# A change to a kernel

A Trainium2 kernel in raw Bass. Each change is traced through the code before it is run; then its result is given, and at the end why.

## The inputs

From the reference program:

~~~python
kernel_name = 'mk_flamingo_gated_d1_seqx_r8_c8f56e'
~~~

The reference program's inputs, by name, type and shape:

~~~text
x: float32 [4, 512, 128]
ctx_1024: float32 [4, 77, 128]
g_xattn: float32 [1]
g_ffn: float32 [1]
L0_xattn_Wq: float32 [128, 128]
L0_xattn_bq: float32 [128]
L0_xattn_Wk: float32 [128, 128]
L0_xattn_bk: float32 [128]
L0_xattn_Wv: float32 [128, 128]
L0_xattn_bv: float32 [128]
L0_xattn_Wo: float32 [128, 128]
L0_xattn_bo: float32 [128]
L0_ffn_Wqkv: float32 [6, 128, 3072]
L0_ffn_q_scale: float32 [6, 64]
L0_ffn_k_scale: float32 [6, 64]
L0_ffn_Wo: float32 [6, 1024, 128]
L0_ffn_ln_g: float32 [6, 128]
L0_ffn_ln_b: float32 [6, 128]
L0_ffn_W1: float32 [6, 128, 682]
L0_ffn_b1: float32 [6, 682]
L0_ffn_W2: float32 [6, 341, 128]
L0_ffn_b2: float32 [6, 128]
~~~

## The kernel

This version passes the check below. Parts that the changes do not touch are left out, as marked.

~~~python
from contextlib import ExitStack
import numpy as np
import concourse.bass as bass
from concourse import mybir
F32 = mybir.dt.float32
BF16 = mybir.dt.bfloat16
ALU = mybir.AluOpType
ACT = mybir.ActivationFunctionType
AX = mybir.AxisListType
P = 128
B, N, C = 4, 512, 128
CTX = 77
DEPTH, HEADS, DH, WIN = 6, 16, 64, 32
INNER = HEADS * DH
DFF = 341
TPG = N // P
GROUPS = DEPTH * B
HALVES = 2
UPG = TPG * HALVES
UNITS = GROUPS * UPG
HU = HEADS // HALVES
HP = HU // 2
UW = HU * DH
NW = P // WIN
BLK = [(0, 128), (128, 128), (256, DFF - 256)]
KO = INNER // P
LN_EPS = 1e-5
NORM_MIN = 1e-12
LN_SHIFT = 2.0 ** 16
SLOTS = UNITS + 22
RINGS = 3
HALF = N // 2
VS = 6
def constants():
    f = np.float32
    half = np.arange(0, DH, 2, dtype=f)
# ... lines 37 to 44 left out
    both = lambda a, b: np.concatenate([a, b], 1)
# ... lines 46 to 54 left out
    first = seen & ((np.arange(P)[:, None] >= WIN) | (j >= WIN))
    mask = np.where(np.stack([first, seen], 1), f(0.0), f(-3.0e38)).astype(f)
    return np.ascontiguousarray(rope), ident, np.ascontiguousarray(mask)
def build(nc, x_in, ctx_in, g_xattn, g_ffn, Wq, bq, Wk, bk, Wv, bv, Wo_x, bo, Wqkv, q_scale, k_scale,
          Wo, ln_g, ln_b, W1, b1, W2, b2, rope_in, mats_in, mask_in, out):
    ctx = ExitStack()
    with ctx:
        def sb(name, shape, dt=F32):
            return ctx.enter_context(nc.sbuf_tensor(name, shape, dt))
        def sem(name):
            return ctx.enter_context(nc.semaphore(name))
        QK = [ctx.enter_context(nc.psum_tensor(f"qk_bank{i}", [P, 2 * UW], F32)) for i in range(2)]
        SC_BANK = ctx.enter_context(nc.psum_tensor("sc_bank", [P, UW], F32))
        RING = [ctx.enter_context(nc.psum_tensor(f"ring_bank{i}", [P, UW], F32)) for i in range(RINGS)]
# ... lines 69 to 96 left out
        seed = sb("seed", [P, 2, 2 * HU])
        step = sb("step", [P, 2 * HU])
        rn = sb("rn", [P, 2, 2 * HU])
        shift_back = sb("shift_back", [P, 1])
        norm_min = sb("norm_min", [P, 2 * HU])
        qT = sb("qT", [P, 2, HP, P])
        kB = sb("kB", [P, HALVES * HP, 2, WIN + N])
        vs = sb("vs", [P, VS, 2, HP, DH])
        vw = sb("vw", [P, 2, NW, 2, HP * DH])
        pr = sb("pr", [P, 2, UW])
        pT = sb("pT", [P, 2, HP, P])
        o = sb("o", [P, 2, UW])
        oT = sb("oT", [P, KO, N])
        mx = sb("mx", [P, 2, HU])
        rs = sb("rs", [P, 2, HU])
        rr = sb("rr", [P, 2, HU])
        free = vw[:, :, :, :, :].rearrange("p k w h n -> p (k w h n)")
        def take(start, groups, width):
            return free[:, start:start + groups * width].rearrange("p (a c) -> p a c", c=width)
        wx_in, wxT = take(0, 4, C), take(512, 4, C)
        ctx_sb, vx = take(1024, B, C)[0:CTX], take(1536, B, C)[0:CTX]
        ctxT, kxT = take(2048, B, CTX), take(2560, B, CTX)
        bcol = sb("bcol", [P, 2])
        gcol = sb("gcol", [P, 2])
        tg = sb("tg", [P, 2])
        quad = lambda ap, n=C: ap.rearrange("p (t c) -> p t c", c=n)
        flat = lambda ap: ap.rearrange("p k q -> p (k q)")
        lane0 = [oT[:, b, :] for b in range(B)]
# ... lines 125 to 151 left out
        vw_dma = [sem(f"vw_dma{i}") for i in range(2)]
        cst_ready = sem("cst_ready")
        zero_ready = sem("zero_ready")
        cols_zero = sem("cols_zero")
        w1_pad = sem("w1_pad")
        vw_zero = sem("vw_zero")
# ... lines 158 to 194 left out
        b_xT = sem("b_xT")
        xT_ready = sem("xT_ready")
        ring_made = [sem(f"ring_made{i}") for i in range(RINGS)]
        ring_read = [sem(f"ring_read{i}") for i in range(RINGS)]
# ... lines 199 to 208 left out
        q_turned = sem("q_turned")
        k_turned = sem("k_turned")
        q_summed = sem("q_summed")
        k_summed = sem("k_summed")
        sc_open = sem("sc_open")
        mask_done = sem("mask_done")
        score_mm = sem("score_mm")
        max_done = sem("max_done")
        sub_done = sem("sub_done")
        exp_done = sem("exp_done")
        sum_done = sem("sum_done")
        rec_done = sem("rec_done")
        dsq_done = sem("dsq_done")
# ... lines 222 to 227 left out
        past = lambda count: max(count, 0)
        def heads(ap, d=DH):
            return ap.rearrange("p (h d) -> p h d", d=d)
        def spread(ap, n):
            return ap.unsqueeze(2).to_broadcast([P, ap.shape[1], n])
        def place(u):
            g, s = u // UPG, u % UPG
            return g, g // B, g % B, s // HALVES, s % HALVES
        def vw_count(u):
            return 16 * sum(2 * NW + (2 if v % UPG >= HALVES else 0) for v in range(u % 2, u + 1, 2))
        turns = {}
        def made(name, i):
            turn = turns[name, i]
            return ring_made[turn % RINGS], turn // RINGS + 1
        def evicted(name, i):
            turn = turns[name, i]
            return ring_read[turn % RINGS], turn // RINGS + 1
        block = ctx.enter_context(nc.Block())
        @block.tensor
        def _(pe):
            def warm(n):
                for _ in range(n):
                    pe.matmul(ps[5][:, 0:P], mean_w[:, :], mean_w[:, :], start=True, stop=True)
# ... lines 251 to 315 left out
            def turn(name, i):
                turns[name, i] = len(turns)
                return turns[name, i]
            def queries_keys(u):
                if not 0 <= u < UNITS:
                    return
                g, layer, b, t, half = place(u)
                if u % UPG == 0 and layer == 0:
                    pe.wait_ge(xT_ready, 2 * (b + 1))
                if u == 1:
                    pe.wait_ge(xT_ready, 4)
                if u % UPG == 0 and layer > 0:
                    pe.wait_ge(*evicted("down", g - B))
                if u % (UPG * B) == 0:
                    pe.wait_ge(w_dma, 16 * 2 * (1 + B * layer))
                pe.wait_ge(qn_done, past(u - 1))
                tok = xT[:, b, t * P:(t + 1) * P]
                for i in range(2):
                    cut = i * INNER + half * UW
                    mm = pe.matmul(QK[u % 2][:, i * UW:(i + 1) * UW], tok, wqkv[:, layer % 2, cut:cut + UW],
                                   start=True, stop=True)
                mm.then_inc(qk_mm, 1)
            def values(u):
                if not 0 <= u < UNITS:
                    return
                g, layer, b, t, half = place(u)
                i = turn("v", u)
                if u == 0:
                    pe.wait_ge(xT_ready, 2 * B)
                cut = 2 * INNER + half * UW
                pe.wait_ge(ring_read[i % RINGS], i // RINGS)
                pe.matmul(RING[i % RINGS][:, :], xT[:, b, t * P:(t + 1) * P], wqkv[:, layer % 2, cut:cut + UW],
                          start=True, stop=True).then_inc(ring_made[i % RINGS], 1)
            def transpose_q(u):
                if not 0 <= u < UNITS:
                    return
                i = turn("q", u)
                pe.wait_ge(ring_read[i % RINGS], i // RINGS)
                pe.wait_ge(q_summed, u + 1)
                for k in range(HP):
                    mm = pe.transpose(RING[i % RINGS][:, k * P:(k + 1) * P], turned[:, u % 2, 0, k * P:(k + 1) * P],
                                      ident[:, :])
                mm.then_inc(ring_made[i % RINGS], 1)
            def transpose_k(u):
                if not 0 <= u < UNITS:
                    return
                i = turn("k", u)
                pe.wait_ge(ring_read[i % RINGS], i // RINGS)
                pe.wait_ge(k_summed, u + 1)
                for k in range(HP):
                    mm = pe.transpose(RING[i % RINGS][:, k * P:(k + 1) * P], turned[:, u % 2, 2, k * P:(k + 1) * P],
                                      ident[:, :])
                mm.then_inc(ring_made[i % RINGS], 1)
            def scores(u):
                if not 0 <= u < UNITS:
                    return
                g, layer, b, t, half = place(u)
                pe.wait_ge(mask_done, u + 1)
                pe.wait_ge(*evicted("q", u))
                for k in range(HP):
                    for w in range(NW):
                        c0 = P * t + WIN * w
                        mm = pe.matmul(heads(SC_BANK[WIN * w:WIN * (w + 1), k * P:(k + 1) * P]),
                                       qT[:, u % 2, k, WIN * w:WIN * (w + 1)],
                                       kB[:, HP * half + k, :, c0:c0 + 2 * WIN], start=False, stop=True,
                                       tile_position=(0, WIN * w), skip_group_check=True)
                mm.then_inc(score_mm, 1)
            def transpose_p(u):
                if not 0 <= u < UNITS:
                    return
                i = turn("p", u)
                pe.wait_ge(ring_read[i % RINGS], i // RINGS)
                pe.wait_ge(exp_done, u + 1)
                for k in range(HP):
                    mm = pe.transpose(RING[i % RINGS][:, k * P:(k + 1) * P], pr[:, u % 2, k * P:(k + 1) * P], ident[:, :])
                mm.then_inc(ring_made[i % RINGS], 1)
            def attend(u):
                if not 0 <= u < UNITS:
                    return
                i = turn("pv", u)
                pe.wait_ge(vw_dma[u % 2], vw_count(u))
                pe.wait_ge(ring_read[i % RINGS], i // RINGS)
                pe.wait_ge(*evicted("p", u))
                for k in range(HP):
                    for w in range(NW):
                        mm = pe.matmul(heads(RING[i % RINGS][WIN * w:WIN * (w + 1), k * P:(k + 1) * P]),
                                       pT[:, u % 2, k, WIN * w:WIN * (w + 1)],
                                       vw[:, u % 2, w, :, k * DH:(k + 1) * DH], start=True, stop=True,
                                       tile_position=(0, WIN * w))
                mm.then_inc(ring_made[i % RINGS], 1)
            def transpose_o(u):
                if not 0 <= u < UNITS:
                    return
                i = turn("o", u)
                pe.wait_ge(ring_read[i % RINGS], i // RINGS)
                pe.wait_ge(*evicted("pv", u))
                for k in range(HP):
                    mm = pe.transpose(RING[i % RINGS][:, k * P:(k + 1) * P], o[:, u % 2, k * P:(k + 1) * P], ident[:, :])
                mm.then_inc(ring_made[i % RINGS], 1)
            def project_out(g, h):
                if not 0 <= g < GROUPS:
                    return
                layer = g // B
                i = turn(f"y{h}", g)
                pe.wait_ge(ring_read[i % RINGS], i // RINGS)
                pe.wait_ge(*evicted("o", UPG * g + UPG // 2 * (h + 1) - 1))
                for k in range(KO):
                    mm = pe.matmul(RING[i % RINGS][:, 0:HALF], wo[:, layer % 2, k, :], oT[:, k, HALF * h:HALF * (h + 1)],
                                   start=(k == 0), stop=(k == KO - 1))
                mm.then_inc(ring_made[i % RINGS], 1)
            def fold_bias(g):
                if not 0 <= g < GROUPS or g % B > 0:
# ... lines 428 to 440 left out
            def mean(g):
                if not 0 <= g < GROUPS:
                    return
                i = turn("mean", g)
                pe.wait_ge(ring_read[i % RINGS], i // RINGS)
                pe.wait_ge(*evicted("y1", g))
                pe.matmul(RING[i % RINGS][:, :], mean_w[:, :], xT[:, g % B, 0:N],
                          start=True, stop=True).then_inc(ring_made[i % RINGS], 1)
            def variance(g):
                if not 0 <= g < GROUPS:
                    return
                i = turn("var", g)
                pe.wait_ge(ring_read[i % RINGS], i // RINGS)
                pe.wait_ge(dsq_done, g + 1)
                pe.matmul(RING[i % RINGS][:, :], mean_w[:, :], dsq[:, :],
                          start=True, stop=True).then_inc(ring_made[i % RINGS], 1)
            def up(name, j, g, k):
                if not 0 <= g < GROUPS:
                    return
                i = turn(f"{name}{k}", g)
                pe.wait_ge(ring_read[i % RINGS], i // RINGS)
                pe.wait_ge(xn_done, g + 1)
                pe.matmul(RING[i % RINGS][:, :], w1[:, DFF * j + k * P:DFF * j + (k + 1) * P], xnT[:, :],
                          start=True, stop=True).then_inc(ring_made[i % RINGS], 1)
            def down(g):
                if not 0 <= g < GROUPS:
                    return
                i = turn("down", g)
                pe.wait_ge(w2_dma, 16 * 2 * (g // B + 1))
                pe.wait_ge(ring_read[i % RINGS], i // RINGS)
                pe.wait_ge(*evicted("a1", g))
                for k, (r, m) in enumerate(BLK):
                    mm = pe.matmul(RING[i % RINGS][:, :], w2[0:m, k, :], uT[0:m, k, :],
                                   start=(k == 0), stop=(k == len(BLK) - 1))
                mm.then_inc(ring_made[i % RINGS], 1)
            def transpose_out(g):
                if not GROUPS - B <= g < GROUPS:
                    return
                i = turn("out", g)
                pe.wait_ge(ring_read[i % RINGS], i // RINGS)
                pe.wait_ge(*evicted("down", g))
                for t in range(TPG):
                    mm = pe.transpose(RING[i % RINGS][:, t * P:(t + 1) * P], xnT[:, t * P:(t + 1) * P], ident[:, :])
                mm.then_inc(ring_made[i % RINGS], 1)
            for n in range(SLOTS):
                g, s = n // UPG, n % UPG
                queries_keys(n)
                attend(n - 5)
                values(n)
                transpose_o(n - 6)
                scores(n - 3)
                transpose_p(n - 4)
                if s == 0:
                    mean(g - 2)
                if s == 2:
                    fold_bias(g - 2)
                if s == 3:
# ... lines 498 to 519 left out
        def _(act):
            act.wait_ge(wxT_mm, 1)
            act.activation(wxT[:, :, :].rearrange("p a c -> p (a c)"), ps[6][:, :], ACT.Copy).then_inc(wxT_ev, 1)
            act.wait_ge(ctxT_mm, 1)
            act.activation(ctxT[:, :, :].rearrange("p b s -> p (b s)"), ps[7][:, 0:B * CTX], ACT.Copy).then_inc(ctxT_ev, 1)
            act.wait_ge(cst_ready, 3)
            act.wait_ge(mats_dma, 16 * 2)
            for b in range(B):
                act.wait_ge(a_xnT, b + 1)
                act.activation(xnT_x[b], first_bank[b][:, :], ACT.Copy).then_inc(a_xnTev, 1)
                if b == 0:
                    act.wait_ge(small_dma, 16 * 6)
# ... lines 532 to 541 left out
            for b in range(B):
                act.wait_ge(a_pT, b + 1)
                act.activation(pT_x[b][0:CTX, :], second_bank[b][0:CTX, :], ACT.Copy).then_inc(a_pTev, 1)
            for b in range(B):
                act.wait_ge(a_rT, b + 1)
                act.activation(rT_x[b], second_bank[b][:, :], ACT.Copy).then_inc(a_rTev, 1)
            for b in range(B):
                act.wait_ge(b_xT, b + 1)
                act.activation(xT[0:64, b, 0:N], second_bank[b][0:64, :], ACT.Copy).then_inc(xT_ready, 1)
                act.activation(xT[64:C, b, 1:N + 1], second_bank[b][64:C, :], ACT.Copy).then_inc(xT_ready, 1)
            act.preload_act_table_set("natural_log_exp_and_others")
            act.wait_ge(zero_ready, 2)
            def squares(u):
                if not 0 <= u < UNITS:
                    return
                act.wait_ge(ss_done, u)
                act.wait_ge(qk_mm, u + 1)
                act.activation(sq[:, :], QK[u % 2][:, :], ACT.Square).then_inc(sq_done, 1)
            def copy_v(u):
                if not 0 <= u < UNITS:
                    return
                i = turns["v", u]
                if u >= VS - 2:
                    act.wait_ge(vw_dma[u % 2], vw_count(u - VS + 2))
                act.wait_ge(ring_made[i % RINGS], i // RINGS + 1)
                act.activation(vs[:, u % VS], RING[i % RINGS][:, :].rearrange("p (k h d) -> p h k d", h=2, d=DH),
                               ACT.Copy).then_inc(ring_read[i % RINGS], 1)
            def norm_seed(u):
                if not 0 <= u < UNITS:
                    return
                act.wait_ge(ssm_done, u + 1)
                act.activation(lnn[:, u % 2, :], ssm[:, u % 2, :], ACT.Ln, scale=LN_SHIFT).then_inc(ln_done, 1)
                act.wait_ge(ln_done, u + 1)
                act.activation(seed[:, u % 2, :], lnn[:, u % 2, :], ACT.Exp, bias=shift_back[:, 0:1],
                               scale=-0.5).then_inc(seed_done, 1)
            def copy_qT(u):
                if not 0 <= u < UNITS:
                    return
                i = turns["q", u]
                act.wait_ge(score_mm, past(u - 1))
                act.wait_ge(ring_made[i % RINGS], i // RINGS + 1)
                act.activation(flat(qT[:, u % 2]), RING[i % RINGS][:, :], ACT.Copy).then_inc(ring_read[i % RINGS], 1)
            def copy_kB(u):
                if not 0 <= u < UNITS:
                    return
                g, layer, b, t, half = place(u)
                i = turns["k", u]
                act.wait_ge(ring_made[i % RINGS], i // RINGS + 1)
                for h in range(2):
                    ev = act.activation(kB[64 * h:64 * h + 64, HP * half:HP * half + HP, h, WIN + P * t:WIN + P * t + P],
                                        RING[i % RINGS][64 * h:64 * h + 64, :].rearrange("p (k q) -> p k q", q=P), ACT.Copy)
                ev.then_inc(ring_read[i % RINGS], 1)
            def fill_mask(u):
                if not 0 <= u < UNITS:
                    return
                if u == 0:
                    act.wait_ge(sc_open, 1)
                act.wait_ge(sub_done, u)
                act.activation(heads(SC_BANK[:, :]), mask_f[:, min(u % UPG // HALVES, 1), :].unsqueeze(1).to_broadcast(
                    [P, HU, 2 * WIN]), ACT.Copy).then_inc(mask_done, 1)
            def exponentials(u):
                if not 0 <= u < UNITS:
                    return
                act.wait_ge(sub_done, u + 1)
                act.activation(pr[:, u % 2, :], pr[:, u % 2, :], ACT.Exp).then_inc(exp_done, 1)
            def copy_pT(u):
                if not 0 <= u < UNITS:
                    return
                i = turns["p", u]
                if u >= 2:
                    act.wait_ge(*made("pv", u - 2))
                act.wait_ge(ring_made[i % RINGS], i // RINGS + 1)
                act.activation(flat(pT[:, u % 2]), RING[i % RINGS][:, :], ACT.Copy).then_inc(ring_read[i % RINGS], 1)
            def copy_oT(u):
                if not 0 <= u < UNITS:
                    return
                g, layer, b, t, half = place(u)
                i = turns["o", u]
                if g > 0:
                    act.wait_ge(*made(f"y{t // 2}", g - 1))
                act.wait_ge(ring_made[i % RINGS], i // RINGS + 1)
                act.activation(oT[:, HP * half:HP * half + HP, t * P:(t + 1) * P],
                               RING[i % RINGS][:, :].rearrange("p (k q) -> p k q", q=P),
                               ACT.Copy).then_inc(ring_read[i % RINGS], 1)
            def square_d(g):
                if not 0 <= g < GROUPS:
                    return
                act.wait_ge(*evicted("mean", g))
                act.activation(dsq[:, :], dT[:, :], ACT.Square).then_inc(dsq_done, 1)
            def rstd_seed(g):
                if not 0 <= g < GROUPS:
                    return
                act.wait_ge(*evicted("var", g))
                act.activation(rstd[:, :], dsq[:, :], ACT.Ln).then_inc(f_ln, 1)
                act.wait_ge(f_ln, g + 1)
                act.activation(rstd[:, :], rstd[:, :], ACT.Exp, scale=-0.5).then_inc(f_seeded, 1)
                act.wait_ge(f_seeded, g + 1)
                act.activation(xnT[:, :], rstd[:, :], ACT.Square, scale=0.5 ** 0.5).then_inc(f_half, 1)
            def gelu_table(g):
                if 0 <= g < GROUPS:
                    act.preload_act_table(ACT.Gelu)
            def exp_table(g):
                if 0 <= g < GROUPS:
                    act.preload_act_table_set("natural_log_exp_and_others")
            def gelu(g, k):
                if not 0 <= g < GROUPS:
                    return
                i, m = turns[f"gate{k}", g], BLK[k][1]
                act.wait_ge(*evicted("fold", g - g % B))
                act.wait_ge(ring_made[i % RINGS], i // RINGS + 1)
                act.activation(uT[0:m, k, :], RING[i % RINGS][0:m, :], ACT.Gelu,
                               bias=b1f[0:m, g // B % 2, 3 + k:4 + k]).then_inc(ring_read[i % RINGS], 1)
            for n in range(SLOTS):
                g, s = n // UPG, n % UPG
# ... lines 656 to 662 left out
                copy_oT(n - 6)
                squares(n)
                copy_pT(n - 4)
                if s == 3:
                    gelu(g - 2, 0)
                    gelu(g - 2, 2)
                copy_kB(n - 2)
                if s == 2:
                    rstd_seed(g - 2)
                if s == 3:
                    gelu(g - 2, 1)
                fill_mask(n - 2)
                if s == 3:
# ... lines 676 to 678 left out
        def _(dve):
            dve.memset(minus_half[:, :], -0.5).then_inc(cst_ready, 1)
            dve.memset(shift_back[:, :], 0.5 * float(np.log(LN_SHIFT))).then_inc(cst_ready, 1)
            dve.memset(norm_min[:, :], NORM_MIN ** 2)
            dve.memset(mean_w[:, :], 1.0 / C).then_inc(cst_ready, 1)
            dve.memset(xT[64:C, :, 0:1], 0.0)
            dve.memset(kB[:, 0:2, :, :], 0.0).then_inc(zero_ready, 1)
            def statistics(b, src, stat):
                for t in range(TPG):
                    dve.bn_stats(stats_x[b][:, t, :], src(b, t)).then_inc(stat, 1)
                dve.wait_ge(stat, 2 * TPG * b + TPG)
                for t in range(TPG):
                    dve.bn_aggr(mv_x[b][:, t, :], stats_x[b][:, t, :]).then_inc(stat, 1)
            def normalise(b, src, dst, stat, rst, done):
                dve.wait_ge(rst, 2 * b + 2)
                dve.wait_ge(stat, 2 * TPG * b + 2 * TPG)
                for t in range(TPG):
                    dve.tensor_scalar(dst[b][:, t, :], src(b, t), mv_x[b][:, t, 0:1], rstd_x[b][:, t:t + 1],
                                      ALU.subtract, ALU.mult).then_inc(done, 1)
# ... lines 698 to 707 left out
            for b in range(B):
# ... lines 709 to 711 left out
                dve.wait_ge(a_mx, b + 1)
                dve.tensor_tensor(pr_x[b], sc, spread(mx_x[b], CTX), ALU.subtract).then_inc(a_sub, 1)
            dve.wait_ge(vx_mm, 1)
            dve.tensor_tensor(vx[:, :, :], heads(ps[7][0:CTX, :], C),
# ... lines 716 to 738 left out
            def sum_squares(u):
                if not 0 <= u < UNITS:
                    return
                dve.wait_ge(sq_done, u + 1)
                dve.tensor_reduce(ss[:, :], heads(sq[:, :]), AX.X, ALU.add).then_inc(ss_done, 1)
            def clamp_squares(u):
                if not 0 <= u < UNITS:
                    return
                dve.wait_ge(ss_done, u + 1)
                dve.tensor_tensor(ssm[:, u % 2, :], ss[:, :], norm_min[:, :], ALU.max).then_inc(ssm_done, 1)
            def newton(u):
                if not 0 <= u < UNITS:
                    return
                sd, r = seed[:, u % 2, :], rn[:, u % 2, :]
                dve.wait_ge(seed_done, u + 1)
                dve.scalar_tensor_tensor(out=step[:, :], in0=sd, scalar=-0.5, in1=sd,
                                         op0=ALU.mult, op1=ALU.mult).then_inc(newton_done, 1)
                dve.wait_ge(newton_done, 2 * u + 1)
                dve.tensor_tensor(step[:, :], step[:, :], ssm[:, u % 2, :], ALU.mult).then_inc(newton_done, 1)
                dve.wait_ge(newton_done, 2 * u + 2)
                dve.scalar_tensor_tensor(out=r, in0=step[:, :], scalar=1.5, in1=sd,
                                         op0=ALU.add, op1=ALU.mult).then_inc(rn_done, 1)
            def scale_k(u):
                if not 0 <= u < UNITS:
                    return
                dve.wait_ge(k_turned, past(2 * (u - 1)))
                dve.wait_ge(rn_done, u + 1)
                dve.tensor_tensor(heads(qkn[:, u % 2, UW:]), heads(QK[u % 2][:, UW:]), spread(rn[:, u % 2, HU:], DH),
                                  ALU.mult).then_inc(kn_done, 1)
            def scale_q(u):
                if not 0 <= u < UNITS:
                    return
                dve.wait_ge(q_turned, past(2 * (u - 1)))
                dve.wait_ge(rn_done, u + 1)
                dve.tensor_tensor(heads(qkn[:, u % 2, 0:UW]), heads(QK[u % 2][:, 0:UW]), spread(rn[:, u % 2, 0:HU], DH),
                                  ALU.mult).then_inc(qn_done, 1)
            def maxima(u):
                if not 0 <= u < UNITS:
                    return
                dve.wait_ge(score_mm, u + 1)
                dve.tensor_reduce(mx[:, u % 2, :], heads(SC_BANK[:, :]), AX.X, ALU.max).then_inc(max_done, 1)
            def less_maxima(u):
                if not 0 <= u < UNITS:
                    return
                if u >= 2:
                    dve.wait_ge(*evicted("p", u - 2))
                dve.wait_ge(max_done, u + 1)
                dve.tensor_tensor(heads(pr[:, u % 2, :]), heads(SC_BANK[:, :]), spread(mx[:, u % 2, :], DH),
                                  ALU.subtract).then_inc(sub_done, 1)
            def sum_p(u):
                if not 0 <= u < UNITS:
                    return
                dve.wait_ge(exp_done, u + 1)
                dve.tensor_reduce(rs[:, u % 2, :], heads(pr[:, u % 2, :]), AX.X, ALU.add).then_inc(sum_done, 1)
            def invert_sum(u):
                if not 0 <= u < UNITS:
                    return
                if u >= 2:
                    dve.wait_ge(*evicted("pv", u - 2))
                dve.wait_ge(sum_done, u + 1)
                dve.reciprocal(rr[:, u % 2, :], rs[:, u % 2, :]).then_inc(rec_done, 1)
            def scale_o(u):
                if not 0 <= u < UNITS:
                    return
                if u >= 2:
                    dve.wait_ge(*evicted("o", u - 2))
                i = turns["pv", u]
                dve.wait_ge(rec_done, u + 1)
                dve.wait_ge(ring_made[i % RINGS], i // RINGS + 1)
                dve.tensor_tensor(heads(o[:, u % 2, :]), heads(RING[i % RINGS][:, :]), spread(rr[:, u % 2, :], DH),
                                  ALU.mult).then_inc(ring_read[i % RINGS], 1)
            def add_attention(g, h):
                if not 0 <= g < GROUPS:
                    return
                i = turns[f"y{h}", g]
                low, high = xT[0:64, g % B, HALF * h:HALF * (h + 1)], xT[64:C, g % B, HALF * h + 1:HALF * (h + 1) + 1]
                dve.wait_ge(ring_made[i % RINGS], i // RINGS + 1)
                dve.tensor_tensor(low, low, RING[i % RINGS][0:64, 0:HALF], ALU.add)
                dve.tensor_tensor(high, high, RING[i % RINGS][64:C, 0:HALF], ALU.add).then_inc(ring_read[i % RINGS], 1)
            def add_bias(g):
                if not 0 <= g < GROUPS or g % B > 0:
                    return
                i, layer = turns["fold", g], g // B
                dve.wait_ge(ring_made[i % RINGS], i // RINGS + 1)
                dve.tensor_tensor(b1f[:, layer % 2, :], RING[i % RINGS][:, 0:6], cols[:, layer, 2:8],
                                  ALU.add).then_inc(ring_read[i % RINGS], 1)
            def centre(g):
                if not 0 <= g < GROUPS:
                    return
                i = turns["mean", g]
                dve.wait_ge(ring_made[i % RINGS], i // RINGS + 1)
                dve.tensor_tensor(dT[:, :], RING[i % RINGS][:, :], xT[:, g % B, 0:N],
                                  ALU.subtract).then_inc(ring_read[i % RINGS], 1)
            def add_eps(g):
                if not 0 <= g < GROUPS:
                    return
                i = turns["var", g]
                dve.wait_ge(ring_made[i % RINGS], i // RINGS + 1)
                dve.tensor_scalar(dsq[:, :], RING[i % RINGS][:, :], LN_EPS, None,
                                  ALU.add).then_inc(ring_read[i % RINGS], 1)
            def rstd_newton(g):
                if not 0 <= g < GROUPS:
                    return
                dve.wait_ge(f_half, g + 1)
                dve.tensor_tensor(dsq[:, :], dsq[:, :], xnT[:, :], ALU.mult).then_inc(f_newton, 1)
                dve.wait_ge(f_newton, g + 1)
                dve.scalar_tensor_tensor(out=rstd[:, :], in0=dsq[:, :], scalar=1.5, in1=rstd[:, :],
                                         op0=ALU.subtract, op1=ALU.mult).then_inc(rstd_done, 1)
            def layer_norm(g):
                if not 0 <= g < GROUPS:
                    return
                dve.wait_ge(rstd_done, g + 1)
                dve.scalar_tensor_tensor(out=xnT[:, :], in0=dT[:, :], scalar=cols[:, g // B, 0:1], in1=rstd[:, :],
                                         op0=ALU.mult, op1=ALU.mult).then_inc(xn_done, 1)
            def gated(g, k):
                if not 0 <= g < GROUPS:
                    return
                i, m = turns[f"a{k}", g], BLK[k][1]
                dve.wait_ge(*evicted(f"gate{k}", g))
                dve.wait_ge(ring_made[i % RINGS], i // RINGS + 1)
                dve.scalar_tensor_tensor(out=uT[0:m, k, :], in0=RING[i % RINGS][0:m, :],
                                         scalar=b1f[0:m, g // B % 2, k:k + 1], in1=uT[0:m, k, :],
                                         op0=ALU.add, op1=ALU.mult).then_inc(ring_read[i % RINGS], 1)
            def add_ffn(g):
                if not 0 <= g < GROUPS:
                    return
                i, layer = turns["down", g], g // B
                low, high = xT[0:64, g % B, 0:N], xT[64:C, g % B, 1:N + 1]
                to = (xnT[0:64, :], xnT[64:C, :]) if layer == DEPTH - 1 else (low, high)
                dve.wait_ge(ring_made[i % RINGS], i // RINGS + 1)
                dve.scalar_tensor_tensor(out=to[0], in0=RING[i % RINGS][0:64, :], scalar=cols[0:64, layer, 8:9], in1=low,
                                         op0=ALU.add, op1=ALU.add)
                dve.scalar_tensor_tensor(out=to[1], in0=RING[i % RINGS][64:C, :], scalar=cols[64:C, layer, 8:9], in1=high,
                                         op0=ALU.add, op1=ALU.add).then_inc(ring_read[i % RINGS], 1)
            def finish(g):
                if not GROUPS - B <= g < GROUPS:
                    return
                i, b = turns["out", g], g % B
                rows = x1[:, TPG * b:TPG * (b + 1), :].rearrange("p t c -> p (t c)")
                dve.wait_ge(ring_made[i % RINGS], i // RINGS + 1)
                dve.scalar_tensor_tensor(out=rows, in0=RING[i % RINGS][:, :], scalar=tg[:, 1:2], in1=rows,
                                         op0=ALU.mult, op1=ALU.add).then_inc(ring_read[i % RINGS], 1)
            for n in range(SLOTS):
                g, s = n // UPG, n % UPG
                sum_p(n - 5)
                newton(n - 2)
                scale_k(n - 2)
                scale_q(n - 2)
                maxima(n - 4)
                invert_sum(n - 5)
                less_maxima(n - 4)
                if s == 1:
                    centre(g - 2)
                if s == 2:
                    add_eps(g - 2)
                if s == 3:
                    add_bias(g - 2)
                if s == 5:
                    gated(g - 2, 2)
# ... lines 898 to 907 left out
                    add_attention(g - 1, 1)
                if s == 4:
                    gated(g - 2, 0)
                scale_o(n - 5)
                if s == 3:
                    layer_norm(g - 2)
                if s == 1:
                    finish(g - 3)
        @block.gpsimd
        def _(pool):
            pool.memset(cols[:, :, :], 0.0).then_inc(cols_zero, 1)
            pool.memset(w1[:, 2 * DFF:], 0.0).then_inc(w1_pad, 1)
            pool.memset(kB[:, 2:, :, :], 0.0).then_inc(zero_ready, 1)
            pool.wait_ge(cst_ready, 1)
            def inverse_roots(stat, rst):
                for b in range(B):
                    pool.wait_ge(stat, 2 * TPG * b + 2 * TPG)
                    pool.tensor_scalar(vare_x[b], mv_x[b][:, :, 1], LN_EPS, None, ALU.add).then_inc(rst, 1)
                    pool.wait_ge(rst, 2 * b + 1)
                    pool.tensor_tensor(rstd_x[b], vare_x[b], minus_half[:, 0:TPG], ALU.pow).then_inc(rst, 1)
            inverse_roots(a_stat, a_rstd)
            pool.wait_ge(cst_dma, 16)
            pool.wait_ge(scale_dma, 16 * 6)
            for t in range(TPG):
                pool.tensor_tensor(tables[:, 0, t, :], rope[:, t, :], scales[:, 0, :], ALU.mult).then_inc(table_ready, 1)
            pool.wait_ge(bo_ready, 1)
            for b in range(B):
                rows = x1[:, TPG * b:TPG * (b + 1), :]
                pool.wait_ge(a_xn, 4 * b + 4)
                pool.tensor_tensor(rows, rows, bo_t.unsqueeze(1).to_broadcast([P, TPG, C]), ALU.add).then_inc(bo_added, 1)
            inverse_roots(b_stat, b_rstd)
            pool.wait_ge(b_xT, B)
            pool.memset(free, 0.0).then_inc(vw_zero, 1)
            halves = lambda ap: ap.rearrange("p (h a d) -> p h a d", a=2, d=DH // 2)
            def turn_by_cos(u, i):
                g, layer, b, t, half = place(u)
                table = tables[:, layer % 2, t, 2 * DH * i:2 * DH * i + DH]
                return pool.tensor_tensor(heads(turned[:, u % 2, 2 * i, :]), heads(qkn[:, u % 2, i * UW:(i + 1) * UW]),
                                          table.unsqueeze(1).to_broadcast([P, HU, DH]), ALU.mult)
            def turn_by_sin(u, i):
                g, layer, b, t, half = place(u)
                table = tables[:, layer % 2, t, 2 * DH * i + DH:2 * DH * (i + 1)]
                return pool.tensor_tensor(
                    halves(turned[:, u % 2, 2 * i + 1, :]), halves(qkn[:, u % 2, i * UW:(i + 1) * UW])[:, :, ::-1, :],
                    table.rearrange("p (a d) -> p a d", a=2).unsqueeze(1).to_broadcast([P, HU, 2, DH // 2]), ALU.mult)
            def turn_q(u):
                if not 0 <= u < UNITS:
                    return
                if u >= 2:
                    pool.wait_ge(*evicted("q", u - 2))
                pool.wait_ge(qn_done, u + 1)
                turn_by_cos(u, 0).then_inc(q_turned, 1)
                turn_by_sin(u, 0).then_inc(q_turned, 1)
            def turn_k(u):
                if not 0 <= u < UNITS:
                    return
                if u >= 2:
                    pool.wait_ge(*evicted("k", u - 2))
                if u % (UPG * B) == 0:
                    pool.wait_ge(table_ready, TPG * (u // (UPG * B) + 1))
                pool.wait_ge(kn_done, u + 1)
                turn_by_cos(u, 1).then_inc(k_turned, 1)
                turn_by_sin(u, 1).then_inc(k_turned, 1)
            def sum_q(u):
                if not 0 <= u < UNITS:
                    return
                pool.wait_ge(q_turned, 2 * u + 2)
                q = turned[:, u % 2, 0, :]
                pool.tensor_tensor(q, q, turned[:, u % 2, 1, :], ALU.add).then_inc(q_summed, 1)
            def sum_k(u):
                if not 0 <= u < UNITS:
                    return
                pool.wait_ge(k_turned, 2 * u + 2)
                k = turned[:, u % 2, 2, :]
                pool.tensor_tensor(k, k, turned[:, u % 2, 3, :], ALU.add).then_inc(k_summed, 1)
            def next_table(g):
                if not 0 <= g < GROUPS - B:
                    return
                layer, part = g // B + 1, g % B
                if part == 0:
                    pool.wait_ge(scale_dma, 16 * 6 * (g // B + 2))
                pool.tensor_tensor(tables[:, (g // B + 1) % 2, part, :], rope[:, part, :], scales[:, layer % 2, :],
                                   ALU.mult).then_inc(table_ready, 1)
# ... lines 991 to 999 left out
        def _(sp):
# ... lines 1001 to 1016 left out
            def layer_scales(layer):
                h = DH // 2
                for i, s in enumerate((q_scale, k_scale)):
                    for dst, src in ((0, 0), (DH, h), (DH + h, 0)):
                        n = DH if dst == 0 else h
                        sp.dma_start(scales[:, layer % 2, 2 * DH * i + dst:2 * DH * i + dst + n],
                                     s[layer:layer + 1, src:src + n].to_broadcast([P, n])).then_inc(scale_dma, 16)
# ... lines 1024 to 1027 left out
            def second_weights(layer):
                sp.dma_start(w2[:, 0:2, :], W2[layer, 0:2 * P, :].rearrange("(i p) n -> p i n", p=P)).then_inc(w2_dma, 16)
                sp.dma_start(w2[0:DFF - 2 * P, 2, :], W2[layer, 2 * P:DFF, :]).then_inc(w2_dma, 16)
# ... lines 1031 to 1041 left out
            def v_copies(u):
# ... lines 1043 to 1047 left out
                if u == 0:
                    sp.wait_ge(vw_zero, 1)
                sp.wait_ge(*evicted("v", u))
                if u >= 2:
                    sp.wait_ge(*made("pv", u - 2))
                for h in range(2):
                    for w in range(NW):
                        if w > 0:
                            sp.dma_start(vw[64 * h:64 * h + 64, k, w, h, :],
                                         rows(src[WIN * (w - 1):WIN * (w + 1), h])).then_inc(vw_dma[k], 16)
                            continue
                        sp.dma_start(vw[64 * h + WIN:64 * h + 64, k, w, h, :],
                                     rows(src[0:WIN, h])).then_inc(vw_dma[k], 16)
                        if s >= HALVES:
                            sp.dma_start(vw[64 * h:64 * h + WIN, k, w, h, :],
                                         rows(vs[P - WIN:P, (u - 2) % VS, h])).then_inc(vw_dma[k], 16)
            def next_projections(g):
                if not 0 <= g < GROUPS - B:
                    return
                q = INNER * 3 // 4
                layer, part = g // B + 1, g % B
                if layer > 1:
                    sp.wait_ge(*evicted("y1", B * (layer - 1) - 1))
                sp.dma_start(wqkv[:, layer % 2, part * q:(part + 1) * q],
                             Wqkv[layer, :, part * q:(part + 1) * q]).then_inc(w_dma, 16)
                sp.dma_start(wo[:, layer % 2, 2 * part:2 * part + 2, :],
                             Wo[layer, 2 * P * part:2 * P * (part + 1), :].rearrange("(k p) n -> p k n", p=P)
                             ).then_inc(w_dma, 16)
            def next_up(g):
                if not 0 <= g < GROUPS - B or g % B != B - 1:
                    return
                sp.wait_ge(*evicted("a1", g))
                sp.dma_start(w1[:, 0:2 * DFF], W1[g // B + 1]).then_inc(w1_dma, 16)
            def next_down(g):
                if not 0 <= g < GROUPS - B or g % B != B - 1:
                    return
                sp.wait_ge(*evicted("down", g))
                second_weights(g // B + 1)
            for n in range(SLOTS):
# ... lines 1087 to 1102 left out
_INS = ["x", "ctx_1024", "g_xattn", "g_ffn", "L0_xattn_Wq", "L0_xattn_bq", "L0_xattn_Wk", "L0_xattn_bk", "L0_xattn_Wv",
        "L0_xattn_bv", "L0_xattn_Wo", "L0_xattn_bo", "L0_ffn_Wqkv", "L0_ffn_q_scale", "L0_ffn_k_scale", "L0_ffn_Wo",
        "L0_ffn_ln_g", "L0_ffn_ln_b", "L0_ffn_W1", "L0_ffn_b1", "L0_ffn_W2", "L0_ffn_b2"]
def kernel(**inputs):
# ... lines 1107 to 1114 left out
    for name, a in given:
        arrays[f"in_{name}_dram"] = a
        args.append(nc.dram_tensor(f"in_{name}_dram", a.shape, _mybir.dt.from_np(a.dtype), kind="ExternalInput").ap())
    out = nc.dram_tensor("out_0_dram", (B, N, C), _mybir.dt.float32, kind="ExternalOutput").ap()
# ... lines 1119 to 1122 left out
~~~

## The check

Each version is built for the chip and then run in the instruction-level simulator with its race detector on. The run must end, and the outputs must be finite and agree with the reference within bounds. A version can fail by a data race, a semaphore race, a deadlock, NaN or inf, wrong values, a read of memory that it has not written, or a refusal by the build. The simulator fills memory that was never written with NaN and refuses most reads of bytes that still belong to an earlier tile.

## Change 1, to the kernel above

~~~diff
--- before.py
+++ after.py
@@ -100,9 +100,9 @@
         shift_back = sb("shift_back", [P, 1])
         norm_min = sb("norm_min", [P, 2 * HU])
         qT = sb("qT", [P, 2, HP, P])
-        kB = sb("kB", [P, HALVES * HP, 2, WIN + N])
+        kT = sb("kT", [P, HALVES * HP, WIN + N])
         vs = sb("vs", [P, VS, 2, HP, DH])
-        vw = sb("vw", [P, 2, NW, 2, HP * DH])
+        vw = sb("vw", [P, 2, NW, HP * DH])
         pr = sb("pr", [P, 2, UW])
         pT = sb("pT", [P, 2, HP, P])
         o = sb("o", [P, 2, UW])
@@ -110,12 +110,10 @@
         mx = sb("mx", [P, 2, HU])
         rs = sb("rs", [P, 2, HU])
         rr = sb("rr", [P, 2, HU])
-        free = vw[:, :, :, :, :].rearrange("p k w h n -> p (k w h n)")
-        def take(start, groups, width):
-            return free[:, start:start + groups * width].rearrange("p (a c) -> p a c", c=width)
-        wx_in, wxT = take(0, 4, C), take(512, 4, C)
-        ctx_sb, vx = take(1024, B, C)[0:CTX], take(1536, B, C)[0:CTX]
-        ctxT, kxT = take(2048, B, CTX), take(2560, B, CTX)
+        chunk = lambda c, groups, width: kT[:, c, WIN:WIN + groups * width].rearrange("p (a c) -> p a c", c=width)
+        wx_in, wxT = chunk(0, 4, C), chunk(1, 4, C)
+        ctx_sb, vx = chunk(2, B, C)[0:CTX], chunk(3, B, C)[0:CTX]
+        ctxT, kxT = chunk(4, B, CTX), chunk(5, B, CTX)
         bcol = sb("bcol", [P, 2])
         gcol = sb("gcol", [P, 2])
         tg = sb("tg", [P, 2])
@@ -366,20 +364,38 @@
                     mm = pe.transpose(RING[i % RINGS][:, k * P:(k + 1) * P], turned[:, u % 2, 2, k * P:(k + 1) * P],
                                       ident[:, :])
                 mm.then_inc(ring_made[i % RINGS], 1)
-            def scores(u):
-                if not 0 <= u < UNITS:
-                    return
+            def score(u, k, w, h):
                 g, layer, b, t, half = place(u)
-                pe.wait_ge(mask_done, u + 1)
-                pe.wait_ge(*evicted("q", u))
-                for k in range(HP):
-                    for w in range(NW):
-                        c0 = P * t + WIN * w
-                        mm = pe.matmul(heads(SC_BANK[WIN * w:WIN * (w + 1), k * P:(k + 1) * P]),
-                                       qT[:, u % 2, k, WIN * w:WIN * (w + 1)],
-                                       kB[:, HP * half + k, :, c0:c0 + 2 * WIN], start=False, stop=True,
-                                       tile_position=(0, WIN * w), skip_group_check=True)
-                mm.then_inc(score_mm, 1)
+                rows, c0 = slice(DH * h, DH * (h + 1)), P * t + WIN * w
+                return pe.matmul(SC_BANK[WIN * w:WIN * (w + 1), (2 * k + h) * DH:(2 * k + h + 1) * DH],
+                                 qT[rows, u % 2, k, WIN * w:WIN * (w + 1)], kT[rows, HP * half + k, c0:c0 + 2 * WIN],
+                                 start=False, stop=True, tile_position=(DH * h, WIN * w), skip_group_check=True)
+            def value(u, k, w, h):
+                rows, bank = slice(DH * h, DH * (h + 1)), RING[turns["pv", u] % RINGS]
+                return pe.matmul(bank[WIN * w:WIN * (w + 1), (2 * k + h) * DH:(2 * k + h + 1) * DH],
+                                 pT[rows, u % 2, k, WIN * w:WIN * (w + 1)], vw[rows, u % 2, w, k * DH:(k + 1) * DH],
+                                 start=True, stop=True, tile_position=(DH * h, WIN * w), skip_group_check=True)
+            def scores_values(us, uv):
+                s_on, v_on = 0 <= us < UNITS, 0 <= uv < UNITS
+                if s_on:
+                    pe.wait_ge(mask_done, us + 1)
+                    pe.wait_ge(*evicted("q", us))
+                if v_on:
+                    i = turn("pv", uv)
+                    pe.wait_ge(vw_dma[uv % 2], vw_count(uv))
+                    pe.wait_ge(ring_read[i % RINGS], i // RINGS)
+                    pe.wait_ge(*evicted("p", uv))
+                for first in range(2):
+                    for k in range(HP):
+                        for w in range(NW):
+                            if s_on:
+                                last_score = score(us, k, w, first)
+                            if v_on:
+                                last_value = value(uv, k, w, 1 - first)
+                if s_on:
+                    last_score.then_inc(score_mm, 1)
+                if v_on:
+                    last_value.then_inc(ring_made[i % RINGS], 1)
             def transpose_p(u):
                 if not 0 <= u < UNITS:
                     return
@@ -388,20 +404,6 @@
                 pe.wait_ge(exp_done, u + 1)
                 for k in range(HP):
                     mm = pe.transpose(RING[i % RINGS][:, k * P:(k + 1) * P], pr[:, u % 2, k * P:(k + 1) * P], ident[:, :])
-                mm.then_inc(ring_made[i % RINGS], 1)
-            def attend(u):
-                if not 0 <= u < UNITS:
-                    return
-                i = turn("pv", u)
-                pe.wait_ge(vw_dma[u % 2], vw_count(u))
-                pe.wait_ge(ring_read[i % RINGS], i // RINGS)
-                pe.wait_ge(*evicted("p", u))
-                for k in range(HP):
-                    for w in range(NW):
-                        mm = pe.matmul(heads(RING[i % RINGS][WIN * w:WIN * (w + 1), k * P:(k + 1) * P]),
-                                       pT[:, u % 2, k, WIN * w:WIN * (w + 1)],
-                                       vw[:, u % 2, w, :, k * DH:(k + 1) * DH], start=True, stop=True,
-                                       tile_position=(0, WIN * w))
                 mm.then_inc(ring_made[i % RINGS], 1)
             def transpose_o(u):
                 if not 0 <= u < UNITS:
@@ -485,10 +487,9 @@
             for n in range(SLOTS):
                 g, s = n // UPG, n % UPG
                 queries_keys(n)
-                attend(n - 5)
                 values(n)
                 transpose_o(n - 6)
-                scores(n - 3)
+                scores_values(n - 3, n - 5)
                 transpose_p(n - 4)
                 if s == 0:
                     mean(g - 2)
@@ -550,7 +551,7 @@
                 act.activation(xT[0:64, b, 0:N], second_bank[b][0:64, :], ACT.Copy).then_inc(xT_ready, 1)
                 act.activation(xT[64:C, b, 1:N + 1], second_bank[b][64:C, :], ACT.Copy).then_inc(xT_ready, 1)
             act.preload_act_table_set("natural_log_exp_and_others")
-            act.wait_ge(zero_ready, 2)
+            act.wait_ge(zero_ready, 1)
             def squares(u):
                 if not 0 <= u < UNITS:
                     return
@@ -581,16 +582,15 @@
                 act.wait_ge(score_mm, past(u - 1))
                 act.wait_ge(ring_made[i % RINGS], i // RINGS + 1)
                 act.activation(flat(qT[:, u % 2]), RING[i % RINGS][:, :], ACT.Copy).then_inc(ring_read[i % RINGS], 1)
-            def copy_kB(u):
+            def copy_kT(u):
                 if not 0 <= u < UNITS:
                     return
                 g, layer, b, t, half = place(u)
                 i = turns["k", u]
                 act.wait_ge(ring_made[i % RINGS], i // RINGS + 1)
-                for h in range(2):
-                    ev = act.activation(kB[64 * h:64 * h + 64, HP * half:HP * half + HP, h, WIN + P * t:WIN + P * t + P],
-                                        RING[i % RINGS][64 * h:64 * h + 64, :].rearrange("p (k q) -> p k q", q=P), ACT.Copy)
-                ev.then_inc(ring_read[i % RINGS], 1)
+                act.activation(kT[:, HP * half:HP * half + HP, WIN + P * t:WIN + P * t + P],
+                               RING[i % RINGS][:, :].rearrange("p (k q) -> p k q", q=P),
+                               ACT.Copy).then_inc(ring_read[i % RINGS], 1)
             def fill_mask(u):
                 if not 0 <= u < UNITS:
                     return
@@ -666,7 +666,7 @@
                 if s == 3:
                     gelu(g - 2, 0)
                     gelu(g - 2, 2)
-                copy_kB(n - 2)
+                copy_kT(n - 2)
                 if s == 2:
                     rstd_seed(g - 2)
                 if s == 3:
@@ -682,7 +682,7 @@
             dve.memset(norm_min[:, :], NORM_MIN ** 2)
             dve.memset(mean_w[:, :], 1.0 / C).then_inc(cst_ready, 1)
             dve.memset(xT[64:C, :, 0:1], 0.0)
-            dve.memset(kB[:, 0:2, :, :], 0.0).then_inc(zero_ready, 1)
+            dve.memset(kT[:, :, 0:WIN], 0.0).then_inc(zero_ready, 1)
             def statistics(b, src, stat):
                 for t in range(TPG):
                     dve.bn_stats(stats_x[b][:, t, :], src(b, t)).then_inc(stat, 1)
@@ -917,7 +917,7 @@
         def _(pool):
             pool.memset(cols[:, :, :], 0.0).then_inc(cols_zero, 1)
             pool.memset(w1[:, 2 * DFF:], 0.0).then_inc(w1_pad, 1)
-            pool.memset(kB[:, 2:, :, :], 0.0).then_inc(zero_ready, 1)
+            pool.memset(vw[:, :, :, :], 0.0).then_inc(vw_zero, 1)
             pool.wait_ge(cst_ready, 1)
             def inverse_roots(stat, rst):
                 for b in range(B):
@@ -936,8 +936,6 @@
                 pool.wait_ge(a_xn, 4 * b + 4)
                 pool.tensor_tensor(rows, rows, bo_t.unsqueeze(1).to_broadcast([P, TPG, C]), ALU.add).then_inc(bo_added, 1)
             inverse_roots(b_stat, b_rstd)
-            pool.wait_ge(b_xT, B)
-            pool.memset(free, 0.0).then_inc(vw_zero, 1)
             halves = lambda ap: ap.rearrange("p (h a d) -> p h a d", a=2, d=DH // 2)
             def turn_by_cos(u, i):
                 g, layer, b, t, half = place(u)
@@ -1053,13 +1051,13 @@
                 for h in range(2):
                     for w in range(NW):
                         if w > 0:
-                            sp.dma_start(vw[64 * h:64 * h + 64, k, w, h, :],
+                            sp.dma_start(vw[64 * h:64 * h + 64, k, w, :],
                                          rows(src[WIN * (w - 1):WIN * (w + 1), h])).then_inc(vw_dma[k], 16)
                             continue
-                        sp.dma_start(vw[64 * h + WIN:64 * h + 64, k, w, h, :],
+                        sp.dma_start(vw[64 * h + WIN:64 * h + 64, k, w, :],
                                      rows(src[0:WIN, h])).then_inc(vw_dma[k], 16)
                         if s >= HALVES:
-                            sp.dma_start(vw[64 * h:64 * h + WIN, k, w, h, :],
+                            sp.dma_start(vw[64 * h:64 * h + WIN, k, w, :],
                                          rows(vs[P - WIN:P, (u - 2) % VS, h])).then_inc(vw_dma[k], 16)
             def next_projections(g):
                 if not 0 <= g < GROUPS - B:
~~~

### Trace

1. Hunks in order.
 - `kB` [P,8,2,544] becomes `kT` [P,8,544]. `vw` loses its parity axis and becomes [P,2,4,256].
 - The prologue views `wx_in, wxT, ctx_sb, vx, ctxT, kxT` move from `vw` to `kT` chunks 0 to 5, columns WIN onward.
 - `scores` and `attend` become `score`, `value` and `scores_values`, with K=64 row tiles and separate banks SC_BANK and RING.
 - The `pv` turn moves behind `v` and `o` in the slot.
 - ACT: `zero_ready` wait 2 becomes 1, and `copy_kB` (two copies) becomes `copy_kT` (one).
 - DVE: the memset covers `kT[:, :, 0:WIN]`.
 - Pool: the `kB` memset goes, the `vw` memset comes early, and the late wait on `b_xT` and memset of `free` go.
 - SP: the `vw` destinations lose `h`.

2. Space: `kB` was 8·2·544·4 = 34816 bytes a partition and `kT` is 17408. `vw` was 16384 and is 8192. Both shrink, so space closes.

3. Does a chunk fit? `chunk(0, 4, C)` takes 512 columns from 32 to 544, exactly the row. `chunk(4, B, CTX)` takes 308. The flattened views stay contiguous along one partition. In bounds.

4. Do the prologue tenants leave before `copy_kT(0)` writes chunks 0 to 3, columns 32..159? ACT first passes `act.wait_ge(b_xT, b + 1)` for all b up to 4. `copy_kT` then waits `ring_made` from a PE transpose that follows the whole PE prologue. The printed consumers are PE matmuls whose results ACT or DVE already took (`wxT_mm`, `ctxT_mm`, `vx_mm`). The DVE write of `vx` precedes PE's use. The DVE memset touches only columns 0..31, disjoint from every chunk. Some prologue lines are left out, but the order of PE completion (the Trainium skill's TensorE page: matmuls finish in program order) covers its reads.

5. Is every `kT` column that is read written? Score t=0, w=0 reads 0..63: 0..31 come from the DVE memset, 32..63 from `copy_kT(0)`. ACT waits `zero_ready` 1 and only then copies, and PE waits for `mask_done` from ACT, so the memset is ordered too. Middle, t=2, w=1: c0=288, reads 288..351, inside t=2's 288..415. Last, t=3, w=3: c0=480, reads 480..543, inside 416..543. The zero blocks are no longer needed, since each matmul contracts only 64 partitions. Closed.

6. Is the one-copy form right? The bank is [128, 4·128] with partition 64h+d. Destination `kT[:, 4*half:+4, 32+128t:+128]` keeps partitions and shape [128,4,128]. `score` with h=1 takes qT and kT on partitions 64..127 and writes columns (2k+1)·64. The old block product put parity h at the same columns. Equal values.

7. Values: `pT` partition 64h+j holds key j of parity h, and `vw` partition 64h+j holds the same keys. Output columns are (2k+h)·64, as before. For w=0 and s<2, rows 64h..64h+31 get no DMA. In unit 0 they hold the Pool zeros, later finite stale data multiplied by exp of a -3e38 mask, zero. `v_copies` keeps `sp.wait_ge(vw_zero, 1)`, and `vw` has no prologue tenant any more, so the removed `b_xT` wait guarded nothing left. Part of `v_copies` is left out; its printed destinations match.

8. Accumulate bits. SC_BANK matmuls use start=False onto an ACT-written mask and need bits already set; `sc_open` still precedes and no printed start=True follows it in that bank. In RING, each `value` has start=True. By the Trainium skill's PSUM page this clears bits of the bank × quadrant, never data, and every column block is written once. The h=1 results survive the h=0 pass. Later users of the ring start with start=True. Closed.

9. Row tiles. The Trainium skill's PSUM page says two TensorE writes from different row tiles into one bank × quadrant at once collide. Interleaved pairs: score h=0 (rows 0) to SC_BANK beside value h=1 (rows 64) to RING, different banks. At the pass change: score(3,3,0) on quadrant 3, value(3,3,1), score(0,0,1) on quadrant 0, value(0,0,0). Same bank, different quadrants. The same quadrant returns with a changed row tile only after score(3,0,0), then three more scores with values between. In slots 3 and 4 values are off: score(3,3,0) is directly followed by score(0,0,1), quadrants 3 and 0; quadrant 0 was last written by score(3,0,0), four instructions earlier. No semaphore orders them, so timing carries this. Addresses are disjoint and queue order holds. A risk that remains, though not a shown conflict.

10. Legal operands? Start partitions are 0 or 64, output starts 0/32/64/96, matching `tile_position=(DH * h, WIN * w)`. K=64, M=32, N=64 fit one bank. Accepted.

11. Increments: the last score and last value carry them; with in-order completion one increment on the last is sound. Unit 0 is slot 3 for scores, slot 5 for values; in the drain, `v_on` alone binds `last_value` and `i`. `made("pv", …)` still finds its turn.

12. Ring order was pv, v, o, p; it is v, o, pv, p. The three turns before p still wait on the last three turns of the previous slot. p now waits for v(n) instead of pv(n-5). `copy_v` is in a left-out call list, but it had to precede `copy_kT(n-2)` already, since the turn after p waited for v(n); no `copy_v` is printed between `copy_oT` and `copy_kT`, so it comes before `copy_pT`. The pv eviction is waited for later than before. ACT consumers placed after `copy_pT` face the same constraint as before.

13. What DVE evicts after `scale_o(n-5)`: only `finish(g-3)` at s=1. If PE's `transpose_out` were among the last turns of slot s=0, then v, o or pv at s=1 would wait on `finish`, which sits behind `scale_o` waiting for pv. Its call lies in lines left out, so this stays open; called at s=1 it is harmless, because pv then precedes it.

14. WAR on `kT`: `copy_kT(8)` rewrites columns read by scores(0) and, at the seam, scores(2). ACT's own earlier `copy_qT` waits on `score_mm` cover both counts. `pT` and `vw` reuse keep their pv waits.

15. Forecast: no printed line gives a fault. The riskiest new access is the second-pass score on rows 64 into SC_BANK, separated by quadrant rotation in the `for w in range(NW)` loop. Behind it stands the moved pv turn against `finish`. A pass is expected, with those two as the reserve.

Verdict before the run: it passes the check (chance of passing: 70 in 100).

### Result

The version failed with a data race.

~~~text
PsumBankConflict: PSUM bank conflict (core 0): PE WRITE(sc_bank) and the earlier PE WRITE(sc_bank) both use PSUM bank 4, partitions 0-31, and nothing orders them: the earlier instruction is PE instruction #182 and engine PE is only synchronized with PE instructions through #166. PSUM collision: two Tensor Engine matmuls from different row tiles (stationary operands at SBUF partitions 0 and 64, tiling mode 64x32) write the same PSUM bank quadrant (partitions 0-31 and 0-31) without ordering. The PE array runs different row tiles of one tiling mode concurrently; on trn2 this is NRT error 1004 (PSUM_COLLISION) at 4 or more fp32 columns per matmul and silently wrong sums at 1-2 columns.
Prior Instruction I-291 :  PE Matmult out=[dt.float32@sc_bank_set+384:[[512, 32], [1, 64]]] in=[dt.float32@kT_set+1632:[[4352, 64], [1, 64]], dt.float32@qT_set+384:[[1024, 64], [1, 32]]] start_tensor_calc=False stop_tensor_calc=True tile_size=(64, 32) tile_position=(0, 0) 
Current Instruction I-295 :  PE Matmult out=[dt.float32@sc_bank_set+64:[[512, 32], [1, 64]]] in=[dt.float32@kT_set+278528:[[4352, 64], [1, 64]], dt.float32@qT_set+65536:[[1024, 64], [1, 32]]] start_tensor_calc=False stop_tensor_calc=True tile_size=(64, 32) tile_position=(64, 0) 
~~~

## Trying a fix

Step 9 found this pair: score(3,0,0), I-291, PE #182, and score(0,0,1), I-295, share SC_BANK partitions 0-31; PE is synchronized only through #166. Queue order is insufficient. Both `score` and `value` need a completion wait between passes; one wait after the first pass covers both banks.

~~~diff
--- before.py
+++ after.py
@@ -212,4 +212,5 @@
         mask_done = sem("mask_done")
         score_mm = sem("score_mm")
+        row_pass = sem("row_pass")
         max_done = sem("max_done")
         sub_done = sem("sub_done")
@@ -387,4 +388,7 @@
                     pe.wait_ge(*evicted("p", uv))
                 for first in range(2):
+                    if first == 1 and (s_on or v_on):
+                        (last_value if v_on else last_score).then_inc(row_pass, 1)
+                        pe.wait_ge(row_pass, us + 1)
                     for k in range(HP):
                         for w in range(NW):
~~~

The last matmul of the first pass carries the increment, and matmuls complete in order, so the wait covers both banks before either changes row tile. Active calls run from `us` 0 to 193 without a gap, so the count at each wait is `us + 1`. One more semaphore is used. The new wait needs only PE's own earlier work. The open question about `finish` and the moved pv turn remains the main risk. Chance of passing: 77 in 100.

The patched version deadlocked.

~~~text
DeadlockException: Deadlock detected!
simulate(): machine quiescent with 15 timeline(s) still parked — deadlock:
  Core 0: ACT waits for PE, PE waits for ACT.
  Core 0: ACT is stuck at I-25591 (Activation, kernel.py:627): ring_made1 (Sem159) is 444 and must be >= 445. PE I-19363 (Matmult, kernel.py:419) would add 1, but comes 4 instructions after I-19359, where PE is stuck; 30 more i
~~~

### A second try, on top of the first

The first fault is gone; the fault left open in step 13 now shows. Counted with the hunks, line 627 is `copy_oT`, line 419 `transpose_o`; the message is cut. Count 445 on ring 1 is turn 1333, likely o(179) in slot 185; its `ring_read` wait needs turn 1330. That is likely the first `out`, read by DVE in `finish(20)`. `finish` follows `scale_o(180)`, which waits for pv(180), now issued behind o(179): a cycle. The ACT named for PE is likely just the next increment of that semaphore, the parked copy itself. Moving pv behind v and o set this off. Reading `out` before `scale_o` breaks the cycle and keeps the interleave.

~~~diff
--- before.py
+++ after.py
@@ -913,9 +913,9 @@
                 if s == 4:
                     gated(g - 2, 0)
+                if s == 1:
+                    finish(g - 3)
                 scale_o(n - 5)
                 if s == 3:
                     layer_norm(g - 2)
-                if s == 1:
-                    finish(g - 3)
         @block.gpsimd
         def _(pool):
~~~

If `out` is issued in slot s=0, PE issues it before the pv that `scale_o` awaits, so the earlier `finish` adds no wait on later PE work and frees the ring for o. No count or space changes. The remaining risk is the unprinted call of `transpose_out`: if it follows pv in slot s=1, the swap could close a new cycle. The turn count speaks against that. Chance of passing: 77 in 100.

The patched version passed the check.

The run confirms the pass with `row_pass` and the moved `finish` together; neither was proven alone, and the patched version was not run on a chip. The patch cures both faults. Row tiles no longer overlap across the pass boundary, and `scale_o` now follows `finish` at s=1. That turn 1330 is `out` remains a guess at left-out lines, as does the reading of ACT.

## Why change 1 failed

The Trainium skill's PSUM page gives the first rule: different row tiles may not write one bank × quadrant at the same time, and software must order them. Before the change `scores` and `attend` contracted all 128 partitions with `tile_position=(0, WIN * w)`, so there was one row tile.

A chip would be exposed as well: the page measured error 1004 from 4 fp32 columns, and these write 64. Whether this spacing overlaps on silicon was not run.

The second rule concerns the ring: a turn waits for the reader of the turn three earlier. That reader must not stand, on its in-order engine, behind work that needs that waiting turn or one issued after it. Before the change `attend(n - 5)` came ahead of `values(n)` and `transpose_o(n - 6)`, so `scale_o` could run and `finish` after it.

The trace in hindsight. Step 9 went wrong. It quoted the rule, reached the exact pair, wrote "No semaphore orders them, so timing carries this", and still ended "not a shown conflict". It let quadrant rotation and queue order stand for a wait. The TensorE page has different row tiles running concurrently with starts about 4 ns apart. "Addresses are disjoint" gives no protection, since the rule goes by bank and quadrant.

Step 8 closed `RING` on accumulate bits alone. The value matmuls change from rows 64 to rows 0 in one bank in the same way, from slot 5.

Step 15 named the right access but credited the `for w in range(NW)` loop as its guard.

Step 13 named the second hazard, `finish` behind `scale_o`, and left it open because the call of `transpose_out` is not printed. The deadlock and the pass of the patched version fit it.

To carry over. When a change splits a matmul's contraction into row tiles, list for each PSUM bank and quadrant every change of row tile within one tiling mode, and require between the two writes a semaphore wait on PE that covers the completion of the earlier one, or an explicit drain of PE; distance in the queue or disjoint columns are no order. When it also moves a turn of a shared ring, recheck that no reader waits behind work that needs the turn which waits for that reader, or a turn issued after it.
